# A change to a kernel

A Trainium2 kernel in Tile for eight cores. Each change is traced through the code before it is run; then its result is given, and at the end why.

## The inputs

From the reference program:

~~~python
kernel_name = 'mk_seq_preln_d1_jaxref_r8_173942'
~~~

The reference program's inputs, by name, type and shape, before any split over the cores:

~~~text
L0_attn_x: bfloat16 [2, 1024, 512]
L0_attn_wq: bfloat16 [512, 512]
L0_attn_wk: bfloat16 [512, 512]
L0_attn_wv: bfloat16 [512, 512]
L0_attn_wo: bfloat16 [512, 512]
L0_ffn_W_base: bfloat16 [512, 512]
L0_ffn_b_base: bfloat16 [512]
L0_ffn_W_router: bfloat16 [8, 512]
L0_ffn_A_stack: bfloat16 [8, 16, 512]
L0_ffn_B_stack: bfloat16 [8, 512, 16]
~~~

## The kernel

This version passes the check below. Lines that stand in the diff are not repeated here, as marked.

~~~python
import numpy as np
import ml_dtypes
import concourse.bass as bass
from concourse import mybir
from concourse.libnrt import get_dma_mask_from_physical, logical_to_physical_core_id, PhysicalAddress
BF = mybir.dt.bfloat16
F32 = mybir.dt.float32
I32 = mybir.dt.int32
ALU = mybir.AluOpType
ACTF = mybir.ActivationFunctionType
AX = mybir.AxisListType
ET = mybir.EngineType
P = 128
S = 1024
D = 512
NT = 8
# ... lines 17 to 22 stand in the diff
    g = ("core_b", "hbm")
    return {
        "L0_attn_x": ("core_a", None, None),
        "L0_attn_wq": (None, g),
        "L0_attn_wk": (None, g),
        "L0_attn_wv": (None, g),
    }
def _tables():
    inv = (1.0 / 10000.0 ** (np.arange(0, HD, 2).astype(np.float32) / HD)).astype(np.float32)
    f = np.outer(np.arange(S), inv).astype(np.float32)
    c, s = np.cos(f), np.sin(f)
    cc = np.repeat(c, 2, axis=1)
    ss = np.stack([-s, s], axis=-1).reshape(S, HD)
    kap = -np.sqrt(2.0 * np.log(np.arange(S) + 1.0))[:, None]
    tab = np.concatenate([cc, ss, kap], axis=1).astype(np.float32)
    return np.ascontiguousarray(tab.reshape(NT, P, 33).transpose(1, 0, 2))
def _target(arm, r):
    node = arm.node_id_4
    phys = logical_to_physical_core_id(arm.logical - arm.logical % 8 + r, node)
    pa = PhysicalAddress.from_phys(phys, node_id=node)
    return pa, get_dma_mask_from_physical(int(arm) % 128, phys)
def _split(mask, n):
    bits = [b for b in range(16) if mask >> b & 1]
    per = len(bits) // n
    return [sum(1 << b for b in bits[i * per:(i + 1) * per]) for i in range(n)]
def kernel(tc, ins, outs):
    nc = tc.nc
    x = ins["L0_attn_x"]
    out = outs[0]
    wq, wk, wv, wo = (ins["L0_attn_" + n] for n in ("wq", "wk", "wv", "wo"))
    Wb, bb, Wr = ins["L0_ffn_W_base"], ins["L0_ffn_b_base"], ins["L0_ffn_W_router"]
    As, Bs = ins["L0_ffn_A_stack"], ins["L0_ffn_B_stack"]
    tabd = nc.inline_tensor(_tables(), name="rope_tab")
    EX = [(0, 512, 128), (512, 512, 128)]
    from contextlib import ExitStack
# ... lines 58 to 64 stand in the diff
        NE = len(EX)
        land = [[cst.tile([P, 8, 256], BF, name=f"land{e}{h}") for h in range(2)] for e in range(NE)]
        recv = [cst.tile([P, 4, EX[e][2]], BF, name=f"recv{e}") for e in range(NE)]
        flag = cst.tile([P, 2], BF, name="flag")
        flags = cst.tile([P, 8, 2], BF, name="flags")
        lall = cst.tile([P, NT, H], F32, name="lall")
        bad = cst.tile([1, 1], I32, name="bad")
        comm = {}
        def collective(extra=0):
            outs_ = [t[:] for u in land for t in u] + [t[:] for t in recv] + ([flags[:]] if extra else [])
            return tc.collective(replica_groups=[list(range(8))], sems=3 * NE + extra, shared_outs=outs_)
        first = ExitStack()
        comm["cc"] = first.enter_context(collective(1))
        nc.scalar.preload_act_table_set("natural_log_exp_and_others")
        xt = cst.tile([P, NT, D], BF, name="xt")
        xv = x[0].rearrange("(n p) d -> p n d", p=P)
        wqk = cst.tile([P, 4, 256], BF, name="wqk")
        wvt = cst.tile([P, 4, 128], BF, name="wvt")
        tab = cst.tile([P, NT, 33], F32, name="tab")
        nc.sync.dma_start(out=xt[:, 0, :], in_=xv[:, 0, :])
        nc.scalar.dma_start(out=wqk[:, :, 128:256], in_=wk.rearrange("(k p) n -> p k n", p=P))
        nc.scalar.dma_start(out=wqk[:, :, 0:128], in_=wq.rearrange("(k p) n -> p k n", p=P))
        nc.sync.dma_start(out=tab[:, 0:2], in_=tabd[:, 0:2])
        nc.sync.dma_start(out=xt[:, 1, :], in_=xv[:, 1, :])
        nc.scalar.dma_start(out=wvt[:], in_=wv.rearrange("(k p) n -> p k n", p=P))
        nc.sync.dma_start(out=tab[:, 2:NT], in_=tabd[:, 2:NT])
        for a in (2, 4, 6):
            nc.sync.dma_start(out=xt[:, a:a + 2, :], in_=xv[:, a:a + 2, :])
        g = nc.sync.partition_id() % 4
        xown = []
        for e, (q0, nq, T) in enumerate(EX):
            t = cst.tile([T, D], BF, name=f"xown{e}")
            nc.sync.dma_start(out=t[:], in_=x[0, bass.ds(g * T + q0, T), :])
            xown.append(t)
        wo_sb = cst.tile([P, 4, D], BF, name="wo_sb")
        nc.sync.dma_start(out=wo_sb[:], in_=wo.rearrange("(k p) n -> p k n", p=P))
        wb_l = cst.tile([P, 4, D], BF, name="wb_l")
        nc.sync.dma_start(out=wb_l[:], in_=Wb.rearrange("(k p) n -> p k n", p=P))
        ar_l = cst.tile([P, D], BF, name="ar_l")
        nc.sync.dma_start(out=ar_l[:], in_=As.rearrange("e r d -> (e r) d"))
        wr_l = cst.tile([8, D], BF, name="wr_l")
        nc.sync.dma_start(out=wr_l[:], in_=Wr[:, :])
        b_l = cst.tile([P, 4, H, 16], BF, name="b_l")
        for ot in range(4):
            nc.sync.dma_start(out=b_l[:, ot], in_=Bs[:, ot * P:(ot + 1) * P, :].rearrange("e o r -> o e r"))
        bias = cst.tile([P, D], BF, name="bias")
        nc.sync.dma_start(out=bias[:], in_=bb[:].partition_broadcast(P))
        ident = cst.tile([P, P], BF, name="ident")
        nc.gpsimd.memset(ident[:], 1.0)
        nc.gpsimd.affine_select(out=ident[:], in_=ident[:], pattern=[[1, P]], compare_op=ALU.is_equal,
                                fill=0.0, base=0, channel_multiplier=-1)
        ones = cst.tile([P, P], BF, name="ones")
        nc.vector.memset(ones[:], 1.0)
        zer = cst.tile([P, D], BF, name="zer")
        nc.vector.memset(zer[:], 0.0)
        epsb = cst.tile([P, 1], F32, name="epsb")
        nc.vector.memset(epsb[:], EPS)
        tinyb = cst.tile([P, 1], F32, name="tinyb")
        nc.vector.memset(tinyb[:], 1e-30)
        qk = [cst.tile([P, 16, 32], BF, name=f"qk{i}") for i in range(3)]
        for i in range(3):
            nc.gpsimd.memset(qk[i][:].rearrange("p a b -> p (a b)").bitcast(F32), 0.0)
            nc.gpsimd.memset(qk[i][:, 8:16, 16:17], 1.0)
        vsb = cst.tile([P, NT, H, VW], BF, name="vsb")
        nc.gpsimd.memset(vsb[:, :, :, 16:17], 1.0)
        KT = [cst.tile([P, S], BF, name=f"KT{h}") for h in range(2)]
        QM = [[cst.tile([P, 4, P], BF, name=f"QM{i}{h}") for h in range(2)] for i in range(3)]
        for q in QM:
            for t in q:
                nc.gpsimd.memset(t[:].rearrange("p c d -> p (c d)").bitcast(F32), 0.0)
        at = [cst.tile([P, EX[e][1]], BF, name=f"at{e}") for e in range(NE)]
        mv = cst.tile([P, NT, 2], F32, name="mv")
        rs = cst.tile([P, NT], F32, name="rs")
        krs = cst.tile([P, H], F32, name="krs")
        def rstd(out_ap, var_ap, n):
            ln = wk_p.tile([P, 8], F32, name="ln")
            w = out_ap.shape[-1]
# ... lines 142 to 148 stand in the diff
            nc.gpsimd.tensor_tensor(wsq[:, :, cs], wqk[:, 0:2, cs], wqk[:, 0:2, cs], op=ALU.mult)
        def scale1():
# ... lines 151 to 159 stand in the diff
        def scale2():
            nc.vector.tensor_tensor(aug[:], tab[:, :, 32:33].to_broadcast([P, NT, H]),
                                    krs[:].unsqueeze(1).to_broadcast([P, NT, H]), op=ALU.mult)
# ... lines 163 to 177 stand in the diff
                pt = ps_s.tile([P, 2, 8, P], BF, name="s")[:, 0, 0:4, :]
            else:
# ... lines 180 to 292 stand in the diff
            la = lall[:].rearrange("p t h -> p (t h)")
            cnt = wk_p.tile([P, 1], F32, name="cnt")
            nc.vector.tensor_scalar(g0[:], la, LMIN, None, op0=ALU.is_ge)
            nc.vector.scalar_tensor_tensor(g1[:], la, LMAX, g0[:], op0=ALU.is_le, op1=ALU.mult, accum_out=cnt[:])
            nc.vector.tensor_copy(flag[:], cnt[:].to_broadcast([P, 2]))
            cc = comm["cc"]
            sem = cc.sems[3 * NE]
            inc = cc.remote_dma_broadcast_einops(flags[:], flag[:], remote_sem=sem, repeat="R p f -> S p R f")
            cc.wait_inc(sem, inc, acquire=[flags[:]])
        def flag_sum():
            cnt = wk_p.tile([P, 1], F32, name="cnt")
            nc.vector.tensor_reduce(cnt[:], flags[:, :, 0], axis=AX.X, op=ALU.add)
            cb = wk_p.tile([P, 1], BF, name="cb")
            nc.vector.tensor_copy(cb[:], cnt[:])
            pc = ps_m.tile([P, 1], F32, name="ps")
            nc.tensor.matmul(pc[0:1, :], lhsT=cb[:], rhs=ones[:, 0:1], start=True, stop=True)
            nc.vector.tensor_scalar(bad[:], pc[0:1, :], float(8 * P * NT * H), None, op0=ALU.is_lt)
        def exchange(e):
            cc = comm["cc"]
            T = EX[e][2]
            for arm in tc.SwitchCoreId([ET.Pool], n=512):
                r = arm.logical % 8
                base, me = r - r % 4, r % 4
                ts = []
                for d, m in zip(range(4), _split(0xFFFF, 4)):
                    pa, mask = _target(arm, base + d)
                    assert mask == 0xFFFF
                    ts.append(bass.RemoteDMATransfer(
                        dma_engine_mask=m, srcs=[at[e][:, d * T:(d + 1) * T]],
                        dsts=[bass.Dst(recv[e][:, me, :], rid=pa.rid, pnc=pa.pnc, write_sem=cc.sems[e].sem)],
                        alu_op=0))
                cc.remote_dma_fused(ts)
            cc.wait_inc(cc.sems[e], 16, acquire=[recv[e][:]])
        yo = [[cst.tile([EX[e][2], 256], BF, name=f"yo{e}{h}") for h in range(2)] for e in range(NE)]
# ... lines 327 to 414 stand in the diff
            sem = cc.sems[NE + 2 * e + hf]
            L = land[e][hf]
            cs = slice(256 * hf, 256 * hf + 256)
            for arm in tc.SwitchCoreId([ET.Pool, ET.SP], n=512):
                r = arm.logical % 8
                pa, mask = _target(arm, 0)
                cc.remote_dma(L[:, r, :], yo[e][hf][:], remote_sem=sem, pid=pa.pnc, routing_id=pa.rid,
                              dma_engine_mask=mask)
                if r == 0:
                    cc.wait_inc(sem, 4 * 16 + 4 * 8, acquire=[L[:]])
# ... lines 425 to 592 stand in the diff
                    for c in range(0, n, 512):
                        w = min(512, n - c)
                        nc.tensor.matmul(s[:, c:c + w], lhsT=QM[t % 3][hh][:, r, :], rhs=KT[hh][:, c:c + w],
                                         start=True, stop=True)
                    sc = wk_p.tile([P, S], F32, name="sc")
                    nc.vector.tensor_copy(sc[:, 0:n], s[:, 0:n])
                    nc.gpsimd.affine_select(out=sc[:, n - P:n], in_=sc[:, n - P:n], pattern=[[-1, P]],
                                            compare_op=ALU.is_ge, fill=-3.0e38, base=0, channel_multiplier=1)
                    mx = wk_p.tile([P, 1], F32, name="mx")
                    nc.vector.tensor_reduce(mx[:], sc[:, 0:n], axis=AX.X, op=ALU.max)
                    nc.vector.tensor_scalar(mx[:], mx[:], -0.25, None, op0=ALU.mult)
                    p = pp.tile([P, S], BF, name="p")
                    nc.scalar.activation(p[:, 0:n], sc[:, 0:n], ACTF.Exp, bias=mx[:], scale=0.25)
                    pt = ps_m.tile([P, NT, P], BF, name="ps")
                    for j in range(t + 1):
                        nc.tensor.transpose(pt[:, j, :], p[:, j * P:(j + 1) * P], ident[:])
                    pT = wk_p.tile([P, NT, P], BF, name="pT")
                    nc.vector.tensor_copy(pT[:, 0:t + 1], pt[:, 0:t + 1])
                    h = 4 * hh + r
                    for j in range(t + 1):
                        nc.tensor.matmul(o[:, h, :], lhsT=pT[:, j, :], rhs=vsb[:, j, h, :],
# ... lines 614 to 619 stand in the diff
                redo(t)
# ... lines 621 to 625 stand in the diff
~~~

## The check

Each version is built for the chip and then run in the instruction-level simulator with its race detector on. The run must end, and the outputs must be finite and agree with the reference within bounds. A version can fail by a data race, a semaphore race, a deadlock, NaN or inf, wrong values, a read of memory that it has not written, or a refusal by the build. The simulator fills memory that was never written with NaN and refuses most reads of bytes that still belong to an earlier tile. Tile gives a tile its slot at its first write; tiles of one tag take their slots in the order in which the code first writes them, while other ready work may be reordered; a deadlock over slots is found when the kernel is built.

## Change 1, to the kernel above

~~~diff
--- before.py
+++ after.py
@@ -17,6 +17,23 @@
 H = 8
 HD = 16
 VW = 17
+ORDER = """
+bn0 ag0 xc0 sq1 rs0 fill:22 T0 bn1 sq0 Te0:A rt0 ag1 fill:5 scm xc1 rs1 JP0 scr rt1 T1 JR0 sc1 JV0 Te1:A bn2
+V0:A fill:4 JP1 sc2 ag2 JA0:D L2 JV1 rs2 L0 L1 xc2 U1_0 JR1 rt2 E1_0:A bn3 JA1:P fill:5 T2 V1:A Te2:A ag3 U0_0
+xc3 U1_1 L3 E0_0:A bn4 JP2 bn5 E1_1:A U0_1 QK0 JR2 L4 rs3 T3 E0_1:D X0 JV2 rt3 JA2:P Te3:D QK1 V2:A ag4 xc4
+MK0 rs4 U1_2 ag5 QK2 X1 E1_2:D U0_2 JP3 E0_2:D rt4 L5 X2 T4 PV0 JR3 QK3 rs5 QK4 Te4:D JA3:P X3 xc5 JP4 F0 MK2
+T5 X4 JR4 U1_3 QK5 rt5 JA4:D E1_3:A U0_3 PV1 E0_3:D L6 PV2 PV3 X5 PV4 Te5:D QK6 bn6 U1_4 QK7 MK5 X6 ag6 E1_4:D
+U0_4 JP5 E0_4:D X7 QK8 L7 JR5 PV5 JV3 X8 JV4 bn7 QK9 JA5:P V4:D V3:A QK10 ag7 X9 F2 U1_5 xc7 U0_5 JV5 E1_5:D
+X10 QK11 MK9 E0_5:D T7 X11 QK12 V5:D MK10 Te7:D F1 rs6 fill:2 QK13 xc6 rs7 rt6 PV6 PV7 rt7 X12 PV8 PV9 T6 F3
+PV10 X13 QK14 Te6:D JP6 X14 QK15 JR6 PV11 PV12 X15 QK16 JA6:P PV13 PV14 X16 QK17 MK15 F4 U1_6 U0_6 OT3 E1_6:D
+X17 QK18 PV15 E0_6:D PV16 X18 PV17 OE3 QK19 OT2 OT0 OT1 X19 QK20 OE2 OE1 OE0 JP7 XC X20 QK21 JR7 PV18 PV19 X21
+QK22 JA7:D U0_7 PV20 E0_7:D X22 QK23 MK21 JV6 F5 U1_7 X23 QK24 V6:D E1_7:D PV21 y0 X24 QK25 JV7 X25 QK26 V7:D
+y1 X26 QK27 e_bn PV22 X27 QK28 e_ag e_xc PV23 PV24 e_rs W4 e_xb X28 QK29 WE4 e_T PV25 X29 e_Te QK30 MK28 e_g
+PV26 X30 e_m QK31 W2 W1 X31 WE2 QK32 WE1 PV27 PV28 e_ex F6 PV29 X32 QK33 e_em PV30 PV31 e_hm X33 QK34 W0 W5
+X34 WE0 e_ph QK35 e_hT WE5 OT6 PV32 X35 OE6 PV33 PV34 OT4 OT5 OE4 OE5 PV35 W3 F7 WE3 fill:2 OT7 OE7 f0 f1 f2
+yo0 yo1 g0 g1
+"""
+WARM = {"y1": 16, "e_xc": 4, "e_g": 4, "f1": 4, "e_ph": 4}
 LMIN, LMAX = 1e-30, 1e28
 EPS = 1e-5
 def input_shard_spec():
@@ -58,7 +75,7 @@
     with ExitStack() as es:
         cst = es.enter_context(tc.sbuf_pool(name="cst", bufs=1))
         wk_p = es.enter_context(tc.sbuf_pool(name="work", bufs=3))
-        pp = es.enter_context(tc.sbuf_pool(name="pp", bufs=4))
+        pp = es.enter_context(tc.sbuf_pool(name="pp", bufs=6))
         ps_s = es.enter_context(tc.psum_pool(name="ps_s", bufs=2))
         ps_o = es.enter_context(tc.psum_pool(name="ps_o", bufs=1))
         ps_m = es.enter_context(tc.psum_pool(name="ps_m", bufs=3))
@@ -142,7 +159,7 @@
             nc.scalar.activation(ln[0:n, 0:w], var_ap, ACTF.Ln, bias=epsb[0:n])
             nc.scalar.activation(out_ap, ln[0:n, 0:w], ACTF.Exp, scale=-0.5)
         wsq = cst.tile([P, 2, 256], BF, name="wsq")
-        qk2 = cst.tile([P, 16], F32, name="nrm2")
+        nrm2 = cst.tile([P, 16], F32, name="nrm2")
         aug = cst.tile([P, NT, H], BF, name="aug")
         def scale0(c):
             cs = slice(128 * c, 128 * c + 128)
@@ -151,9 +168,15 @@
             psw = ps_m.tile([P, D], F32, name="ps")
             for k in range(2):
                 nc.tensor.matmul(psw[:, 0:256], lhsT=ones[:], rhs=wsq[:, k, :], start=(k == 0), stop=(k == 1))
-            nc.vector.tensor_reduce(qk2[:], psw[:, 0:256].rearrange("p (h d) -> p h d", d=HD), axis=AX.X, op=ALU.add)
+            tiles[0]["w"] = psw
+        def scale1b():
+            psw = tiles[0]["w"]
+            nc.vector.tensor_reduce(nrm2[:], psw[:, 0:256].rearrange("p (h d) -> p h d", d=HD), axis=AX.X, op=ALU.add)
             pr = wk_p.tile([P, H], F32, name="pr")
-            nc.vector.tensor_tensor(pr[:], qk2[:, 0:8], qk2[:, 8:16], op=ALU.mult)
+            nc.vector.tensor_tensor(pr[:], nrm2[:, 0:8], nrm2[:, 8:16], op=ALU.mult)
+            tiles[0]["pr"] = pr
+        def scale1c():
+            pr = tiles[0]["pr"]
             ln = wk_p.tile([P, 8], F32, name="ln")
             nc.scalar.activation(ln[:], pr[:], ACTF.Ln, scale=0.25, bias=tinyb[:])
             nc.scalar.activation(krs[:], ln[:], ACTF.Exp, scale=0.5)
@@ -163,15 +186,26 @@
         def L(i):
             nc.gpsimd.tensor_copy(qk[i % 3][:, 0:8, 16], aug[:, i, :])
         tiles = [dict() for _ in range(NT)]
-        def A(i):
-            st = wk_p.tile([P, 6], F32, name="st")
+        def evac(eng, out_, in_, scale=None):
+            if eng == "A":
+                nc.scalar.activation(out_, in_, ACTF.Copy, scale=1.0 if scale is None else scale)
+            elif scale is None:
+                nc.vector.tensor_copy(out_, in_)
+            else:
+                nc.vector.tensor_scalar(out_, in_, scale, None, op0=ALU.mult)
+        def BN(i):
+            st = tiles[i]["st"] = wk_p.tile([P, 6], F32, name="st", bufs=8)
             nc.vector.bn_stats(st[:], xt[:, i, :])
-            nc.vector.bn_aggr(mv[:, i, :], st[:])
-            xc = wk_p.tile([P, D], BF, name="xc", bufs=4)
+        def AG(i):
+            nc.vector.bn_aggr(mv[:, i, :], tiles[i]["st"][:])
+        def XC(i):
+            xc = tiles[i]["xc"] = wk_p.tile([P, D], BF, name="xc", bufs=8)
             nc.vector.tensor_scalar(xc[:], xt[:, i, :], mv[:, i, 0:1], None, op0=ALU.subtract)
-            tiles[i]["xc"] = xc
-        def RS(a, b):
-            rstd(rs[:, a:b], mv[:, a:b, 1], P)
+        def RS(i):
+            rstd(rs[:, i:i + 1], mv[:, i:i + 1, 1], P)
+        def RT(i):
+            tr = tiles[i]["tr"] = wk_p.tile([P, 32], F32, name="tr", bufs=8)
+            nc.gpsimd.tensor_scalar(tr[:], tab[:, i, 0:32], rs[:, i:i + 1], 0.0, op0=ALU.mult, op1=ALU.add)
         def T(i):
             src = tiles[i]["xc"][:]
             if i < 2:
@@ -180,113 +214,90 @@
                 pt = ps_m.tile([P, 4, P], BF, name="ps")[:]
             for k in range(4):
                 nc.tensor.transpose(pt[:, k, :], src[:, k * P:(k + 1) * P], ident[:])
-            xT = wk_p.tile([P, 4, P], BF, name="xT", bufs=4)
-            if i < 4:
-                nc.scalar.activation(xT[:], pt, ACTF.Copy)
-            else:
-                nc.vector.tensor_copy(xT[:], pt)
-            tiles[i]["xT"] = xT
-        def RT(i):
-            tr = wk_p.tile([P, 32], F32, name="tr")
-            nc.gpsimd.tensor_scalar(tr[:], tab[:, i, 0:32], rs[:, i:i + 1], 0.0, op0=ALU.mult, op1=ALU.add)
-            tiles[i]["tr"] = tr
-        def JP(i, half=None):
-            if half in (None, 0):
-                tiles[i]["pj"] = ps_m.tile([P, 384], F32, name="ps")
-                tiles[i]["pv"] = tiles[i]["pj"]
-            else:
-                tiles[i]["pv"] = ps_m.tile([P, 384], F32, name="ps")
-            xT = tiles[i]["xT"]
-            for w, c0, c1 in ((wqk, 0, 256), (wvt, 256, 384))[slice(None) if half is None else slice(half, half + 1)]:
-                for k in range(4):
-                    nc.tensor.matmul(tiles[i]["pv" if c0 else "pj"][:, c0:c1], lhsT=xT[:, k, :], rhs=w[:, k, :], start=(k == 0),
-                                     stop=(k == 3), skip_group_check=True)
+            tiles[i]["pt"] = pt
+        def TE(i, eng):
+            xT = tiles[i]["xT"] = wk_p.tile([P, 4, P], BF, name="xT", bufs=8)
+            evac(eng, xT[:], tiles[i]["pt"])
+        def JP(i):
+            pj, xT = ps_m.tile([P, 256], F32, name="ps"), tiles[i]["xT"]
+            for k in range(4):
+                nc.tensor.matmul(pj[:], lhsT=xT[:, k, :], rhs=wqk[:, k, :], start=(k == 0), stop=(k == 3))
+            tiles[i]["pj"] = pj
+        def JV(i):
+            pv, xT = ps_m.tile([P, 128], F32, name="ps"), tiles[i]["xT"]
+            for k in range(4):
+                nc.tensor.matmul(pv[:], lhsT=xT[:, k, :], rhs=wvt[:, k, :], start=(k == 0), stop=(k == 3))
+            tiles[i]["pv"] = pv
+        def V(i, eng):
+            evac(eng, vsb[:, i, :, 0:16], tiles[i]["pv"][:].rearrange("p (h d) -> p h d", h=H), rs[:, i:i + 1])
         def JR(i):
-            pj = tiles[i]["pj"]
-            tr = tiles[i]["tr"]
-            a = wk_p.tile([P, 16, HD], F32, name="ra")
-            b = wk_p.tile([P, 16, HD], F32, name="rb")
-            src = pj[:, 0:256].rearrange("p (h d) -> p h d", h=16)
+            pj, tr = tiles[i]["pj"], tiles[i]["tr"]
+            a = wk_p.tile([P, 16, HD], F32, name="ra", bufs=8)
+            b = wk_p.tile([P, 16, HD], F32, name="rb", bufs=8)
+            src = pj[:].rearrange("p (h d) -> p h d", h=16)
             nc.vector.tensor_tensor(a[:], src, tr[:, 0:16].unsqueeze(1).to_broadcast([P, 16, HD]), op=ALU.mult)
-            s4 = pj[:, 0:256].rearrange("p (h d t) -> p h d t", h=16, t=2)
+            s4 = pj[:].rearrange("p (h d t) -> p h d t", h=16, t=2)
             b4 = b[:].rearrange("p h (d t) -> p h d t", t=2)
             sn = tr[:, 16:32].rearrange("p (d t) -> p d t", t=2)
             for t in range(2):
                 nc.vector.tensor_tensor(b4[:, :, :, t], s4[:, :, :, 1 - t],
                                         sn[:, :, t].unsqueeze(1).to_broadcast([P, 16, 8]), op=ALU.mult)
-            q = qk[i % 3]
-            add = nc.gpsimd if i > 0 else nc.vector
-            add.tensor_tensor(q[:, :, 0:16], a[:], b[:], op=ALU.add)
-            if i >= 4:
-                V(i)
-        def V(i):
-            vs = tiles[i]["pv"]
-            vs = vs[:, 256:384].rearrange("p (h d) -> p h d", h=H)
-            r = rs[:, i:i + 1]
-            if i < 4:
-                nc.scalar.activation(vsb[:, i, :, 0:16], vs, ACTF.Copy, scale=r)
-            else:
-                nc.vector.tensor_scalar(vsb[:, i, :, 0:16], vs, r, None, op0=ALU.mult)
-        def U(i):
+            tiles[i]["ab"] = a, b
+        def JA(i, eng):
+            a, b = tiles[i]["ab"]
+            (nc.gpsimd if eng == "P" else nc.vector).tensor_tensor(qk[i % 3][:, :, 0:16], a[:], b[:], op=ALU.add)
+        def U(i, hh):
             q = qk[i % 3][:].rearrange("p a b -> p (a b)")
-            for hh in range(2):
-                pq = ps_m.tile([P, 2, P], BF, name="ps")
-                for z in range(2):
-                    c0 = (2 * z + hh) * P
-                    nc.tensor.transpose(pq[:, z, :], q[:, c0:c0 + P], ident[:])
-                if hh and i < 4:
-                    def cp(o_, i_):
-                        nc.scalar.activation(o_, i_, ACTF.Copy)
-                else:
-                    cp = nc.vector.tensor_copy
-                cp(KT[hh][:, i * P:(i + 1) * P], pq[:, 1, :])
-                for r in range(4):
-                    pr = slice(32 * r, 32 * r + 32)
-                    cp(QM[i % 3][hh][pr, r, :], pq[pr, 0, :])
+            pq = tiles[i]["pq", hh] = ps_m.tile([P, 2, P], BF, name="ps")
+            for z in range(2):
+                c0 = (2 * z + hh) * P
+                nc.tensor.transpose(pq[:, z, :], q[:, c0:c0 + P], ident[:])
+        def UE(i, hh, eng):
+            pq = tiles[i]["pq", hh]
+            evac(eng, KT[hh][:, i * P:(i + 1) * P], pq[:, 1, :])
+            for r in range(4):
+                pr = slice(32 * r, 32 * r + 32)
+                evac(eng, QM[i % 3][hh][pr, r, :], pq[pr, 0, :])
         def jorder(t):
             return list(range(t + 1)) if t < 4 else [t] + list(range(t))
         blocks = [(t, j) for t in range(NT) for j in jorder(t)]
-        pts = {}
-        otile = {}
-        o2 = ps_o.tile([P, 2, H, VW], F32, name="o")
+        ss, pts = {}, {}
+        bank = ps_o.tile([P, 512], F32, name="o")
+        o2 = bank[:, 0:2 * H * VW].rearrange("p (z h w) -> p z h w", z=2, h=H)
         def QK(n):
             t, j = blocks[n]
-            s = ps_s.tile([P, 2, 4, P], F32, name="s")
+            s = ss[n] = ps_s.tile([P, 2, 4, P], F32, name="s")
             for hh in range(2):
                 nc.tensor.matmul(s[:, hh], lhsT=KT[hh][:, j * P:(j + 1) * P],
                                  rhs=QM[t % 3][hh][:].rearrange("p a q -> p (a q)"),
                                  start=True, stop=True)
-            p = pp.tile([P, 8, P], BF, name="p")
-            nc.scalar.activation(p[:], s[:].rearrange("p a b q -> p (a b) q"), ACTF.Exp, scale=0.25)
-            if j == t:
-                for hh in range(2):
-                    sl = p[:, 4 * hh:4 * hh + 4]
-                    nc.gpsimd.affine_select(out=sl, in_=sl, pattern=[[0, 4], [1, P]], compare_op=ALU.is_ge,
-                                            fill=0.0, base=0, channel_multiplier=-1)
-            pts[n] = p
+        def EXP(n):
+            p = pts[n] = pp.tile([P, 8, P], BF, name="p")
+            nc.scalar.activation(p[:], ss.pop(n)[:].rearrange("p a b q -> p (a b) q"), ACTF.Exp, scale=0.25)
+        def MASK(n):
+            for hh in range(2):
+                sl = pts[n][:, 4 * hh:4 * hh + 4]
+                nc.gpsimd.affine_select(out=sl, in_=sl, pattern=[[0, 4], [1, P]], compare_op=ALU.is_ge,
+                                        fill=0.0, base=0, channel_multiplier=-1)
         def PV(n):
             t, j = blocks[n]
-            if j == jorder(t)[0]:
-                otile[t] = o2[:, t % 2]
-            o, p = otile[t], pts.pop(n)
+            o, p = o2[:, t % 2], pts.pop(n)
             for h in range(H):
                 nc.tensor.matmul(o[:, h, :], lhsT=p[:, h, :], rhs=vsb[:, j, h, :],
                                  start=(j == jorder(t)[0] and h == 0), stop=(j == jorder(t)[-1]), skip_group_check=True)
-            if j == jorder(t)[-1]:
-                finish(t)
         def finish(t):
-            o = otile.pop(t)
+            o = o2[:, t % 2]
             li = lall[:, t, :]
             nc.vector.reciprocal(li, o[:, :, 16])
-            on = wk_p.tile([P, H, HD], BF, name="on")
+            on = tiles[t]["on"] = wk_p.tile([P, H, HD], BF, name="on", bufs=8)
             nc.vector.tensor_tensor(on[:], o[:, :, 0:16], li.unsqueeze(2).to_broadcast([P, H, HD]), op=ALU.mult)
-            tiles[t]["on"] = on
         def OT(t):
-            pt = ps_m.tile([P, P], BF, name="ps")
+            pt = tiles[t]["po"] = ps_m.tile([P, P], BF, name="ps")
             nc.tensor.transpose(pt[:], tiles[t]["on"][:].rearrange("p h d -> p (h d)"), ident[:])
+        def OE(t):
             e = t // 4
             off = t * P - EX[e][0]
-            nc.vector.tensor_copy(at[e][:, off:off + P], pt[:])
+            nc.vector.tensor_copy(at[e][:, off:off + P], tiles[t]["po"][:])
         def flag_send():
             g0 = wk_p.tile([P, NT * H], F32, name="g0")
             g1 = wk_p.tile([P, NT * H], F32, name="g1")
@@ -327,88 +338,110 @@
         WT = cst.tile([P, 4, D], BF, name="WT")
         AT = cst.tile([P, 4, 136], BF, name="AT")
         B2 = cst.tile([P, D], BF, name="B2")
-        def prep():
-            for k in range(4):
+        wtile = {}
+        def W(k):
+            if k < 4:
                 pt = ps_m.tile([P, 4, P], BF, name="ps")
                 for ot in range(4):
                     nc.tensor.transpose(pt[:, ot, :], wb_l[:, ot, k * P:(k + 1) * P], ident[:])
+            elif k == 4:
+                pt = ps_m.tile([P, 4, 136], BF, name="ps")
+                for c in range(4):
+                    nc.tensor.transpose(pt[:, c, 0:128], ar_l[:, c * P:(c + 1) * P], ident[:])
+                    nc.tensor.transpose(pt[:, c, 128:136], wr_l[:, c * P:(c + 1) * P], ident[0:8, 0:8])
+            else:
+                pt = ps_m.tile([P, 4, P], BF, name="ps")
+                for ot in range(4):
+                    nc.tensor.transpose(pt[:, ot, :], b_l[:, ot].rearrange("p e r -> p (e r)"), ident[:])
+            wtile[k] = pt
+        def WE(k):
+            pt = wtile[k]
+            if k < 4:
                 nc.vector.tensor_copy(WT[:, k, :], pt[:].rearrange("p a b -> p (a b)"))
-                yield
-            pt = ps_m.tile([P, 4, 136], BF, name="ps")
-            for k in range(4):
-                nc.tensor.transpose(pt[:, k, 0:128], ar_l[:, k * P:(k + 1) * P], ident[:])
-                nc.tensor.transpose(pt[:, k, 128:136], wr_l[:, k * P:(k + 1) * P], ident[0:8, 0:8])
-            nc.vector.tensor_copy(AT[:], pt[:])
-            yield
-            pt = ps_m.tile([P, 4, P], BF, name="ps")
-            for ot in range(4):
-                nc.tensor.transpose(pt[:, ot, :], b_l[:, ot].rearrange("p e r -> p (e r)"), ident[:])
-            nc.vector.tensor_scalar(B2[:], pt[:].rearrange("p a b -> p (a b)"), 2.0, None, op0=ALU.mult)
-            yield
+            elif k == 4:
+                nc.vector.tensor_copy(AT[:], pt[:])
+            else:
+                nc.vector.tensor_scalar(B2[:], pt[:].rearrange("p a b -> p (a b)"), 2.0, None, op0=ALU.mult)
         def epilogue(e):
             T = EX[e][2]
             R = recv[e]
-            y = ps_m.tile([P, D], F32, name="ps")
-            nc.tensor.matmul(y[0:T, :], lhsT=ident[0:T, 0:T], rhs=xown[e][:], start=True, stop=False)
-            for s in range(4):
-                nc.tensor.matmul(y[0:T, :], lhsT=R[:, s, :], rhs=wo_sb[:, s, :], start=False, stop=(s == 3))
-                if s == 1:
-                    yield
-            st = wk_p.tile([P, 6], F32, name="st")
-            mv2 = wk_p.tile([P, 2], F32, name="mv2")
-            rs2 = wk_p.tile([P, 1], F32, name="rs2")
-            nc.vector.bn_stats(st[0:T], y[0:T, :])
-            nc.vector.bn_aggr(mv2[0:T], st[0:T])
-            x1c = wk_p.tile([P, D], BF, name="x1c", bufs=2)
-            nc.vector.tensor_scalar(x1c[0:T], y[0:T, :], mv2[0:T, 0:1], None, op0=ALU.subtract)
-            yield
-            yield
-            pt = ps_m.tile([P, 4, T], BF, name="ps")
-            for k in range(4):
-                nc.tensor.transpose(pt[:, k, :], x1c[0:T, k * P:(k + 1) * P], ident[0:T, 0:T])
-            x1T = wk_p.tile([P, 4, T], BF, name="x1T", bufs=2)
-            nc.vector.tensor_copy(x1T[:], pt[:])
-            rstd(rs2[0:T], mv2[0:T, 1:2], T)
-            x1b = wk_p.tile([P, D], F32, name="x1b", bufs=2)
-            nc.vector.tensor_tensor(x1b[0:T], y[0:T, :], bias[0:T], op=ALU.add)
-            yield
-            gg = ps_m.tile([P, 136], F32, name="ps")
-            for k in range(4):
-                nc.tensor.matmul(gg[0:T], lhsT=x1T[:, k, :], rhs=AT[:, k, :], start=(k == 0), stop=(k == 3))
-            m8 = wk_p.tile([P, 8], F32, name="m8")
-            lg = gg[0:T, 128:136]
-            nc.vector.max(out=m8[0:T], in_=lg)
-            nb = wk_p.tile([P, 1], F32, name="nb")
-            nc.vector.tensor_scalar(nb[0:T], m8[0:T, 0:1], rs2[0:T], -1.0, op0=ALU.mult, op1=ALU.mult)
-            ex = wk_p.tile([P, 8], F32, name="ex")
-            nc.scalar.activation(ex[0:T], lg, ACTF.Exp, bias=nb[0:T], scale=rs2[0:T])
-            em = wk_p.tile([P, 8], F32, name="em")
-            sm = wk_p.tile([P, 1], F32, name="sm")
-            nc.vector.scalar_tensor_tensor(em[0:T], lg, m8[0:T, 1:2], ex[0:T], op0=ALU.is_ge, op1=ALU.mult,
-                                           accum_out=sm[0:T])
-            nc.vector.reciprocal(sm[0:T], sm[0:T])
-            hm = wk_p.tile([P, 8, 16], BF, name="hm")
-            nc.vector.scalar_tensor_tensor(hm[0:T], gg[0:T, 0:128].rearrange("p (e r) -> p e r", e=8), sm[0:T],
-                                           em[0:T].unsqueeze(2).to_broadcast([T, 8, 16]),
-                                           op0=ALU.mult, op1=ALU.mult)
-            f = ps_m.tile([P, D], F32, name="ps")
-            for k in range(4):
-                nc.tensor.matmul(f[0:T], lhsT=x1T[:, k, :], rhs=WT[:, k, :], start=(k == 0), stop=False,
+            v = {}
+            def y0():
+                y = v["y"] = ps_m.tile([P, D], F32, name="ps")
+                nc.tensor.matmul(y[0:T, :], lhsT=ident[0:T, 0:T], rhs=xown[e][:], start=True, stop=False)
+                nc.tensor.matmul(y[0:T, :], lhsT=R[:, 0, :], rhs=wo_sb[:, 0, :], start=False, stop=False)
+            def y1():
+                for s in range(1, 4):
+                    nc.tensor.matmul(v["y"][0:T, :], lhsT=R[:, s, :], rhs=wo_sb[:, s, :], start=False, stop=(s == 3))
+            def bn():
+                st = v["st"] = wk_p.tile([P, 6], F32, name="st", bufs=8)
+                nc.vector.bn_stats(st[0:T], v["y"][0:T, :])
+            def ag():
+                mv2 = v["mv"] = wk_p.tile([P, 2], F32, name="mv2")
+                nc.vector.bn_aggr(mv2[0:T], v["st"][0:T])
+            def xc():
+                x1c = v["xc"] = wk_p.tile([P, D], BF, name="x1c", bufs=2)
+                nc.vector.tensor_scalar(x1c[0:T], v["y"][0:T, :], v["mv"][0:T, 0:1], None, op0=ALU.subtract)
+            def rs_():
+                rs2 = v["rs"] = wk_p.tile([P, 1], F32, name="rs2")
+                rstd(rs2[0:T], v["mv"][0:T, 1:2], T)
+            def tr():
+                pt = v["pt"] = ps_m.tile([P, 4, T], BF, name="ps")
+                for k in range(4):
+                    nc.tensor.transpose(pt[:, k, :], v["xc"][0:T, k * P:(k + 1) * P], ident[0:T, 0:T])
+            def te():
+                x1T = v["xT"] = wk_p.tile([P, 4, T], BF, name="x1T", bufs=2)
+                nc.vector.tensor_copy(x1T[:], v["pt"][:])
+            def xb():
+                x1b = v["xb"] = wk_p.tile([P, D], F32, name="x1b", bufs=2)
+                nc.vector.tensor_tensor(x1b[0:T], v["y"][0:T, :], bias[0:T], op=ALU.add)
+            def gg():
+                g_ = v["g"] = ps_m.tile([P, 136], F32, name="ps")
+                for k in range(4):
+                    nc.tensor.matmul(g_[0:T], lhsT=v["xT"][:, k, :], rhs=AT[:, k, :], start=(k == 0), stop=(k == 3))
+            def mx():
+                m8 = v["m8"] = wk_p.tile([P, 8], F32, name="m8")
+                nc.vector.max(out=m8[0:T], in_=v["g"][0:T, 128:136])
+                nb = v["nb"] = wk_p.tile([P, 1], F32, name="nb")
+                nc.vector.tensor_scalar(nb[0:T], m8[0:T, 0:1], v["rs"][0:T], -1.0, op0=ALU.mult, op1=ALU.mult)
+            def ex():
+                ex_ = v["ex"] = wk_p.tile([P, 8], F32, name="ex")
+                nc.scalar.activation(ex_[0:T], v["g"][0:T, 128:136], ACTF.Exp, bias=v["nb"][0:T], scale=v["rs"][0:T])
+            def em():
+                em_ = v["em"] = wk_p.tile([P, 8], F32, name="em")
+                sm = v["sm"] = wk_p.tile([P, 1], F32, name="sm")
+                nc.vector.scalar_tensor_tensor(em_[0:T], v["g"][0:T, 128:136], v["m8"][0:T, 1:2], v["ex"][0:T],
+                                               op0=ALU.is_ge, op1=ALU.mult, accum_out=sm[0:T])
+                nc.vector.reciprocal(sm[0:T], sm[0:T])
+            def hm():
+                h_ = v["hm"] = wk_p.tile([P, 8, 16], BF, name="hm")
+                nc.vector.scalar_tensor_tensor(h_[0:T], v["g"][0:T, 0:128].rearrange("p (e r) -> p e r", e=8),
+                                               v["sm"][0:T], v["em"][0:T].unsqueeze(2).to_broadcast([T, 8, 16]),
+                                               op0=ALU.mult, op1=ALU.mult)
+            def f(c):
+                if c == 0:
+                    v["f"] = ps_m.tile([P, D], F32, name="ps")
+                for k in (2 * c, 2 * c + 1):
+                    nc.tensor.matmul(v["f"][0:T], lhsT=v["xT"][:, k, :], rhs=WT[:, k, :], start=(k == 0), stop=False,
+                                     skip_group_check=True)
+            def ph():
+                p_ = v["ph"] = ps_m.tile([P, P], BF, name="ps")
+                nc.tensor.transpose(p_[:, 0:T], v["hm"][0:T].rearrange("p e r -> p (e r)"), ident[0:T, 0:T])
+            def hT():
+                h_ = v["hT"] = wk_p.tile([P, P], BF, name="hT")
+                nc.vector.tensor_copy(h_[:, 0:T], v["ph"][:, 0:T])
+            def f2():
+                nc.tensor.matmul(v["f"][0:T], lhsT=v["hT"][:, 0:T], rhs=B2[:], start=False, stop=True,
                                  skip_group_check=True)
-                if k == 1:
-                    yield
-            yield
-            ph = ps_m.tile([P, P], BF, name="ps")
-            nc.tensor.transpose(ph[:, 0:T], hm[0:T].rearrange("p e r -> p (e r)"), ident[0:T, 0:T])
-            hT = wk_p.tile([P, P], BF, name="hT")
-            nc.vector.tensor_copy(hT[:, 0:T], ph[:, 0:T])
-            yield
-            nc.tensor.matmul(f[0:T], lhsT=hT[:, 0:T], rhs=B2[:], start=False, stop=True, skip_group_check=True)
-            for hf in range(2):
+            def yo_(hf):
                 cs = slice(256 * hf, 256 * hf + 256)
-                nc.vector.scalar_tensor_tensor(yo[e][hf][:], f[0:T, cs], rs2[0:T], x1b[0:T, cs],
+                nc.vector.scalar_tensor_tensor(yo[e][hf][:], v["f"][0:T, cs], v["rs"][0:T], v["xb"][0:T, cs],
                                                op0=ALU.mult, op1=ALU.add)
-                gather(e, hf)
+            return {"y0": y0, "y1": y1, "e_bn": bn, "e_ag": ag, "e_xc": xc, "e_rs": rs_, "e_T": tr, "e_Te": te,
+                    "e_xb": xb, "e_g": gg, "e_m": mx, "e_ex": ex, "e_em": em, "e_hm": hm,
+                    "f0": lambda: f(0), "f1": lambda: f(1), "e_ph": ph, "e_hT": hT, "f2": f2,
+                    "yo0": lambda: yo_(0), "g0": lambda: gather(e, 0),
+                    "yo1": lambda: yo_(1), "g1": lambda: gather(e, 1)}
         def gather(e, hf):
             q0, nq, T = EX[e]
             cc = comm["cc"]
@@ -425,168 +458,65 @@
                     for b in range(2):
                         ov = out[b, q0:q0 + nq, cs].rearrange("(g p) d -> p g d", p=P)
                         nc.sync.dma_start(out=ov, in_=L[:, 4 * b:4 * b + 4, :])
-        def chain(*gs):
-            for gen in gs:
-                yield from gen
-        from collections import deque
-        N = len(blocks)
-        pend = deque()
-        def pv_ready(n):
-            while pend:
-                m = pend[0]
-                t, j = blocks[m]
-                lag = 3 if j == t else 2
-                if n is not None and n - m < lag:
-                    break
-                pend.popleft()
-                PV(m)
-                if j == jorder(t)[-1]:
-                    fin.append((n if n is not None else N, t))
-        fin = []
+        warm = []
         def fill(k):
-            w = ps_m.tile([P, D], F32, name="ps")
             for _ in range(k):
-                nc.tensor.matmul(w[:], lhsT=zer[:, 0:P], rhs=zer[:], start=True, stop=True)
-        def stats(i, rsb=None):
-            A(i)
-            if rsb:
-                RS(*rsb)
-                for k in range(*rsb):
-                    RT(k)
-        def slot(f, *a):
-            return lambda: f(*a)
-        def X(a, b):
-            for i in range(a, b):
-                A(i)
-            RS(a, b)
-            for i in range(a, b):
-                RT(i)
-        def LU(i):
-            L(i)
-            U(i)
-        plan = {
-            6: [slot(RS, 4, 6), slot(RT, 4), slot(RT, 5), slot(JP, 4), slot(JR, 4), slot(A, 6), slot(A, 7)],
-            7: [slot(L, 4)],
-            8: [slot(U, 4), slot(T, 5)],
-            9: [slot(JP, 5), slot(JR, 5)],
-            10: [slot(L, 5), slot(RS, 6, 8), slot(RT, 6), slot(RT, 7)],
-            11: [slot(U, 5)],
-            12: [slot(T, 6)],
-            13: [slot(JP, 6), slot(JR, 6)],
-            14: [slot(L, 6)],
-            15: [slot(U, 6)],
-            17: [slot(T, 7)],
-            18: [slot(JP, 7), slot(JR, 7)],
-            19: [slot(L, 7)],
-            20: [slot(U, 7)],
-        }
-        PREP = {16, 21, 22, 23, 24, 25}
-        ALL = {ET.PE, ET.Activation, ET.DVE, ET.Pool}
-        bg = prep()
-        eps = deque()
-        def step(n):
-            QK(n)
-            pend.append(n)
-            pv_ready(n)
-            while fin and fin[0][0] < n:
-                _, ft = fin.pop(0)
-                OT(ft)
-                if ft == 3:
-                    exchange(0)
-                    eps.append((27, epilogue(0)))
-            for f in plan.get(n, ()):
-                f()
-            if n in PREP:
-                next(bg, None)
-            if eps and eps[0][0] <= n:
-                if next(eps[0][1], "end") == "end":
-                    eps.popleft()
-        with tc.manual_schedule(engines=ALL):
-            fill(7)
-            X(0, 1)
-            T(0)
-            scale0(1)
-            scale0(0)
-            A(1)
-            JP(0, 0)
-            RS(1, 2)
-            T(1)
-            scale1()
-            RT(1)
-            JR(0)
-            scale2()
-            L(0)
-            L(1)
-            L(2)
-            JP(1, 0)
-            fill(2)
-            U(0)
-            JR(1)
-            A(2)
-            JP(0, 1)
-            V(0)
-            step(0)
-            RS(2, 3)
-            RT(2)
-            T(2)
-            JP(1, 1)
-            V(1)
-            U(1)
-            JP(2)
-            JR(2)
-            A(3)
-            step(1)
-            step(2)
-            V(2)
-            RS(3, 4)
-            RT(3)
-            T(3)
-            U(2)
-            JP(3)
-            JR(3)
-            A(4)
-            step(3)
-            L(3)
-            V(3)
-            step(4)
-            U(3)
-            A(5)
-            step(5)
-            T(4)
-        with tc.manual_schedule(engines={ET.Activation}):
-            for n in range(6, N):
-                step(n)
-        with tc.manual_schedule(engines=ALL):
-            pv_ready(None)
-            for _, ft in fin:
-                OT(ft)
+                nc.tensor.matmul(bank[:, 272:512], lhsT=zer[:, 0:P], rhs=zer[:, 0:240], start=not warm, stop=True,
+                                 skip_group_check=True)
+                warm.append(k)
+        fill(12)
+        ops = {"sq0": lambda e: scale0(0), "sq1": lambda e: scale0(1), "scm": lambda e: scale1(),
+               "scr": lambda e: scale1b(), "sc1": lambda e: scale1c(), "sc2": lambda e: scale2(),
+               "XC": lambda e: exchange(0)}
+        for i in range(NT):
+            for nm, fn in (("bn", BN), ("ag", AG), ("xc", XC), ("rs", RS), ("rt", RT), ("T", T), ("JP", JP), ("JV", JV),
+                           ("JR", JR), ("L", L), ("F", finish), ("OT", OT), ("OE", OE)):
+                ops[f"{nm}{i}"] = lambda e, fn=fn, i=i: fn(i)
+            for nm, fn in (("Te", TE), ("V", V), ("JA", JA)):
+                ops[f"{nm}{i}"] = lambda e, fn=fn, i=i: fn(i, e)
+            for hh in range(2):
+                ops[f"U{hh}_{i}"] = lambda e, i=i, hh=hh: U(i, hh)
+                ops[f"E{hh}_{i}"] = lambda e, i=i, hh=hh: UE(i, hh, e)
+        for n in range(len(blocks)):
+            for nm, fn in (("QK", QK), ("X", EXP), ("MK", MASK), ("PV", PV)):
+                ops[f"{nm}{n}"] = lambda e, fn=fn, n=n: fn(n)
+        for k in range(6):
+            ops[f"W{k}"] = lambda e, k=k: W(k)
+            ops[f"WE{k}"] = lambda e, k=k: WE(k)
+        for nm, fn in epilogue(0).items():
+            ops[nm] = lambda e, fn=fn: fn()
+        with tc.manual_schedule(engines={ET.PE, ET.Activation, ET.DVE, ET.Pool}):
+            for o in ORDER.split():
+                nm, _, e = o.partition(":")
+                if nm == "fill":
+                    fill(int(e))
+                else:
+                    ops[nm](e)
             exchange(1)
             flag_send()
-            for gen in [g for _, g in eps]:
-                for _ in gen:
-                    pass
-            fill(5)
-            for i, _ in enumerate(epilogue(1)):
-                if i == 1:
-                    fill(7)
-                elif i in (3, 6, 7):
-                    fill(2)
-                if i == 6:
+            fill(16)
+            for nm, fn in epilogue(1).items():
+                fn()
+                if nm in WARM:
+                    fill(WARM[nm])
+                if nm == "e_hT":
                     flag_sum()
         first.close()
         def redo(t):
-            A(t)
-            RS(t, t + 1)
-            RT(t)
-            T(t)
+            for fn in (BN, AG, XC, RS, RT, T):
+                fn(t)
+            TE(t, "D")
             JP(t)
             JR(t)
-            if t < 4:
-                V(t)
+            JA(t, "D")
+            JV(t)
+            V(t, "D")
             nc.gpsimd.memset(qk[t % 3][:, 0:8, 16:17], 0.0)
-            U(t)
+            for hh in range(2):
+                U(t, hh)
+                UE(t, hh, "D")
             n = (t + 1) * P
-            o = otile[t] = o2[:, t % 2]
+            o = o2[:, t % 2]
             for hh in range(2):
                 for r in range(4):
                     s = ps_s.tile([P, S], F32, name="s")
@@ -614,6 +544,7 @@
                                          start=(h == 0 and j == 0), stop=(j == t), skip_group_check=True)
             finish(t)
             OT(t)
+            OE(t)
         rv = nc.values_load(bad[0:1, 0:1], min_val=0, max_val=1)
         with tc.If(rv > 0):
             for t in range(NT):
@@ -621,5 +552,5 @@
             with collective() as comm["cc"]:
                 for e in range(NE):
                     exchange(e)
-                    for _ in epilogue(e):
-                        pass
+                    for fn in epilogue(e).values():
+                        fn()
~~~

### Trace

1. The hunks in order.
- `ORDER` and `WARM` are added.
- `pp` goes from 4 to 6 slots.
- `qk2` becomes `nrm2`, and scale1 splits into `scm`, `scr`, `sc1`, passing `psw` and `pr` through `tiles[0]`.
- `A` splits into BN/AG/XC; T, JP/JV, JR/JA, U/UE, QK/EXP/MASK and OT/OE split likewise; tags `st`, `xc`, `xT`, `tr`, `ra`, `rb`, `on` get `bufs=8`.
- `o2` becomes columns 0:272 of `bank` in `ps_o`; `fill` writes columns 272:512.
- `prep` becomes W/WE, and the epilogue becomes a dict of closures.
- The driver becomes one loop over `ORDER`.
- `redo` and the fallback call the new pieces.

2. PSUM space. `s` is 2·4·128·4 = 4096 bytes, so two banks times two slots give 4. `bank` is 512·4 = 2048 bytes, one bank. `ps` has three slots of one bank; its largest tile, `[P, NT, P]` BF, is 2048 bytes. The total is 8 of 8, so it fits.

3. SBUF growth per partition: `pp` +4 KiB, `xc` and `xT` +4 KiB each, `ra`/`rb` +5 KiB each, the rest about 2 KiB, so roughly 24 KiB. The printed constants (land 16, xt 8, QM 6, weights and the like) plus work tiles stay far below 208 KiB. Closed.

4. Does the order starve the three `ps` slots? Live tiles by hand:
- scm, JP0 (2); scr and JR0 free both; JV0 then V0.
- JP1, JV1, U1_0 (3); JR1 and E1_0 leave JV1; T2 (2); V1 and Te2 leave none.
- U0_0, U1_1 (2), E0_0, JP2 (2), E1_1, U0_1 (2), JR2, T3 (2), E0_1, JV2 (2), Te3, V2: none.
- Middle: U1_5, U0_5, JV5 (3); E1_5 and E0_5 leave JV5; T7 (2); V5, Te7: none.
- U1_6, U0_6, OT3 (3); E1_6, E0_6, OE3: none. OT2, OT0, OT1 (3), then OE2, OE1, OE0.
- y0, JV7 (2), V7, W4 (2), `e_xb` ends y, WE4; e_T/e_Te; e_g, W2, W1 (3), WE2, WE1, e_hm; W0, W5 (2), WE0, e_ph (2), e_hT, WE5.
- OT6/OE6, OT4 with OT5, W3/WE3, OT7/OE7, then f.

Never four. In epilogue(1), y and e_T's tile, then g with f, then f with ph and `flag_sum`'s `pc`, stay within three.

5. The two `s` slots. T0 and T1 take one each, ended by Te0 and Te1. QK1 and QK2 overlap after X0; X1 and X2 precede QK3 and QK4; X3, X4 precede QK5; QK6 and QK7 follow X5; QK8 follows X7. From then on each QK runs at most one ahead of its X. No third live tile.

6. The six `p` slots. The widest stretch is after PV5: X6 to X11 hold p6..p11, exactly six, and `PV6 PV7` come before X12. Later X26 leaves p22..p26, X31 leaves p27..p31, and PV32 precedes X35. It fits, with nothing spare at X11.

7. Does each read find its data?
- Te0 precedes JP0, Te1 JP1, and so on; T7 before T6 is fine because xc7 stands ahead of T7 and xc6 ahead of T6.
- rs3 precedes rt3 and V3; ag6 and ag7 precede rs6 and rs7.
- sc2 precedes L2, L0, L1. JA0 and L0 precede U1_0.
- V3:A precedes PV6..PV9; V4 precedes PV10; V5 PV15; V6 PV21; V7 PV28.
- Diagonal blocks are n = 0, 2, 5, 9, 10, 15, 21, 28, exactly the MK entries; each comes after its X and before its PV.
- WE4 precedes e_g, WE0..WE3 precede f0 and f1, WE5 precedes f2.
- OE0..OE3 precede XC, which precedes y0; OE4..OE7 precede `exchange(1)`.

8. Are rotating buffers overwritten too early? `qk[i % 3]`: L3 comes after U0_0, L4 after U0_1, L5 after U0_2, L6 after U0_3, L7 after U0_4. JA3..JA7 also follow the transposes of i−3. `QM[t % 3]`: E1_3 is after QK0, E1_4 after QK2 (QK7 already issued), E1_5 after QK5, E1_6 after QK9, E0_7 after QK14. Each pair also ends before its own QK: E0_3 before QK6, E0_4 before QK10, E0_5 before QK15, E0_6 before QK21, E1_7 before QK28. Tile adds the semaphores from these accesses.

9. Can the warm-up matmuls damage attention sums, sharing a bank? Only the first has `start=not warm` true, in `fill(12)`, before any PV. The Trainium skill says a first_mm clears written bits over the whole bank. PV0 therefore clears the fill's bits too, and the next fill overwrites with zeros. A fill cannot clear PV bits, so running sums survive. Fill columns are never read.

10. Can one query tile's start hurt the other half of `o2`? PV appears in ascending n throughout, so t's group is complete before t+1's start. Data stay; only bits go. Half reuse: F0 precedes PV3, F1 PV6, F2 PV10, F3 PV15, F4 PV21, F5 PV28, and F6, F7 follow PV27 and PV35. VectorE's read against TensorE's fill or PV in this bank would be a collision, by the Trainium skill's PSUM page. Both go through one tile, `bank`, and Tile serialises a same-bank pair of two engines within a tensor. Closed.

11. Operand legality. Pool gets only SBUF operands: RT reads `tab`, JA reads `a` and `b`, L reads `aug`, MASK works on `p`. `evac` on "A" or "D" reads PSUM and writes SBUF. Matmul outputs are at most 512 fp32 columns.

12. Cross-core order. All cores run the same list: XC, then g0, g1, `exchange(1)`, flags, then epilogue(1). Each send stands before the matching wait in `exchange`, and in `gather` core 0's own `remote_dma` precedes its wait. Semaphores `e` and `NE + 2*e + hf` and their counts are untouched. No cycle.

13. Closures and `redo`. `tiles` is defined before any call of `scale1`. `redo` pairs T/TE, JP/JR, JV/V, U/UE and OT/OE in order, and the dict in the fallback keeps y0 to g1 in dependency order. The dict iterates e_rs before e_m, and yo0 before g0.

14. Forecast: no fault follows from the printed lines. The riskiest new access is `fill` into `bank[:, 272:512]` beside live sums, closed by `start=not warm` and the shared tile. Left over is unseen builder behaviour in such a large reordering.

Verdict before the run: it passes the check (chance of passing: 83 in 100).

### Result

The version passed the check.

## Why change 1 passed

A near version deadlocked:

~~~text
concourse.bass_interp.DeadlockException: Deadlock detected!
Tile on_773 (needed by I-774, InstTensorTensor from kernel.py::293) is waiting for a slot of tag 'on' (without tag= or offset=, a tile's tag is its name) of pool 'work' (bufs=3); all of that tag's slots are held by on_511, on_666, on_714.
If the tiles on a line above must be live at the same time, raise bufs= for their tag or give some of them another tag.
Core 0, ins I-775, InstMatmult from kernel.py::286 deadlocked waiting for instruction I-774, InstTensorTensor from kernel.py::293 to complete in instruction I-775
[cut]
~~~

From that version to this one (the hunks that bear on the fault; 5 others are left out):

~~~diff
--- before.py
+++ after.py
@@ -290,5 +290,5 @@
             li = lall[:, t, :]
             nc.vector.reciprocal(li, o[:, :, 16])
-            on = tiles[t]["on"] = wk_p.tile([P, H, HD], BF, name="on")
+            on = tiles[t]["on"] = wk_p.tile([P, H, HD], BF, name="on", bufs=8)
             nc.vector.tensor_tensor(on[:], o[:, :, 0:16], li.unsqueeze(2).to_broadcast([P, H, HD]), op=ALU.mult)
         def OT(t):
~~~

The place where the near version broke was the `on` tag. In `ORDER` the finishes run `F0`, `F2`, `F1`, `F3`, `F4` before the first reader, `OT3`; then come `OT2`, `OT0`, `OT1`. Five `on` tiles are therefore live at once. `wk_p` has `bufs=3`, and `name="on", bufs=8` overrides it, so five fit, and no later stretch needs more (at most `F4`, `F5`, `F6` together).

The near version kept the pool's three. Its message names tag 'on' with bufs=3, slots held by on_511, on_666 and on_714 (likely `F0`, `F2`, `F1`), and on_773 waiting (likely `F3`). I-774 is the tensor_tensor into that tile. I-775, a matmul (likely the first of `PV10`), waits for it, as both use the one PSUM tile `bank`. Under `manual_schedule` the TensorE order puts that matmul, and `OT3`, which reads the waiting tile itself, before the transposes of `OT2`, `OT0` and `OT1`, which alone would release a slot.

The rule, from the message and the code: tiles live together under one tag need that many slots when the written order forbids an earlier release. The other widened tags and the `start=not warm` change were not isolated by this run.

On a chip. No chip run of this version is shown, and a pass in the simulator leaves that open.

The trace in hindsight. The forecast was right, but the trace never counted the tag that mattered. Step 3 priced `on` only as bytes ("the rest about 2 KiB"), and step 8's rotating buffers were only `qk` and `QM`. No step looked at live tiles of `on`, `xc`, `xT` or `ra`; the pass was partly unearned.

The counts that were made hold on recount: three `ps` tiles at most, two `s`, six `p` (p6 to p11 at `X11`), and 8 PSUM banks. The pass settles the doubt in step 14 about builder behaviour, for the build and simulator only. The trace's guard for the shared bank, `start=not warm`, agrees with the Trainium skill; the near version, which stopped at the deadlock, does not test it.

To carry over. When a written schedule moves a tile's consumer far from its producer, count, for every tag (small work tiles included), how many are written before the first is last read, and compare with that tag's `bufs`.
